# A change to a kernel

A Trainium2 kernel in Tile. Each change is traced through the code before it is run; then its result is given, and at the end why.

## The inputs

From the reference program:

~~~python
kernel_name = 'mk_seq_preln_d1_jaxref_r4_15a2a5'
~~~

The reference program's inputs, by name, type and shape:

~~~text
L0_attn_hidden_states: float32 [4, 1024, 512]
L0_attn_Wq: float32 [512, 2048]
L0_attn_Wk: float32 [512, 2048]
L0_attn_Wv: float32 [512, 2048]
L0_attn_conv_q: float32 [2048, 4]
L0_attn_conv_k: float32 [2048, 4]
L0_attn_conv_v: float32 [2048, 4]
L0_attn_Wf1: float32 [512, 128]
L0_attn_Wf2: float32 [128, 128]
L0_attn_Wb: float32 [512, 16]
L0_attn_A_log: float32 [16]
L0_attn_dt_bias: float32 [128]
L0_attn_Wg: float32 [512, 2048]
L0_attn_bg: float32 [2048]
L0_attn_norm_w: float32 [128]
L0_attn_Wo: float32 [2048, 512]
L0_ffn_gate_W: float32 [6, 512]
L0_ffn_W1: float32 [6, 512, 352]
L0_ffn_b1: float32 [6, 352]
L0_ffn_W2: float32 [6, 352, 512]
L0_ffn_b2: float32 [6, 512]
~~~

## The kernel

This version passes the check below. Parts that the changes do not touch are left out, as marked.

~~~python
from contextlib import ExitStack
import numpy as np
import concourse.bass as bass
import concourse.tile as tile
from concourse import mybir
from concourse._compat import with_exitstack
F32 = mybir.dt.float32
I32 = mybir.dt.int32
U32 = mybir.dt.uint32
AF = mybir.ActivationFunctionType
ALU = mybir.AluOpType
AX = mybir.AxisListType
PSUM = bass.MemoryType.PSUM
P = 128
D = 512
KC = D // P
DK = 128
NG = 8
NH = 4
SUB = 32
LEVELS = [64, 32, 16, 8, 4, 2, 1]
INNER = [16, 8, 4, 2, 1]
NF = len(LEVELS) + 2
TB = 256
CPB = TB // P
FF = 352
NFC = (FF + P - 1) // P
NE = 6
L2_EPS = 1e-6
LN_EPS = 1e-5
RMS_EPS = 1e-5
SCALE = DK ** -0.5
# ... lines 33 to 38 left out
    for half in LEVELS:
        mid = t // (2 * half) * (2 * half) + half
# ... lines 41 to 47 left out
    for half in INNER:
# ... lines 49 to 51 left out
    for half in INNER:
# ... lines 53 to 61 left out
    return np.concatenate([np.asarray(v, np.float32) for v in parts.values()], 1), at
CONSTS, AT = _constants()
# ... lines 64 to 88 left out
):
    nc = tc.nc
    B, T, _ = x.shape
    H = Wq.shape[1] // DK
    NCH = T // P
    NHG = H // NH
    NBLK = T // TB
    cp = ctx.enter_context(tc.tile_pool(name="cp", bufs=1))
    wp = ctx.enter_context(tc.tile_pool(name="wp", bufs=1))
    bp = ctx.enter_context(tc.tile_pool(name="bp", bufs=1))
    kp = ctx.enter_context(tc.tile_pool(name="kp", bufs=2))
    sp = ctx.enter_context(tc.tile_pool(name="sp", bufs=2))
    dp = ctx.enter_context(tc.tile_pool(name="dp", bufs=2, space=bass.MemoryType.DRAM))
    pc = ctx.enter_context(tc.tile_pool(name="pc", bufs=3, space=PSUM))
    pf_ = ctx.enter_context(tc.tile_pool(name="pf", bufs=5, space=PSUM))
    def chain_bank(name, shape):
        return pc.tile(shape, F32, tag="chain", name=name)
    def front_bank(name, shape):
        return pf_.tile(shape, F32, tag="front", name=name)
    bank = front_bank
    def later_half(ap, half, k=1):
        return ap.rearrange("p s (n two z) -> p s n two z", two=2, z=half)[:, :, :, k, :]
    def early_half(ap, half):
        return later_half(ap, half, 0)
    cst = cp.tile([P, CONSTS.shape[1]], F32, tag="cst", name="cst")
    nc.sync.dma_start(cst, consts)
    def const(k):
        return cst[:, AT[k][0] : AT[k][1]]
    ident = const("ident")
    spans = const("spans")
    keeps = {half: const(f"keep{half}").bitcast(U32) for half in INNER}
    lowers = {half: const(f"lower{half}").bitcast(U32) for half in INNER}
    eye = const("eye").bitcast(U32)
    eyef = const("eye")
    ones = const("ones")
    down = const("down")
    rows = const("rows")
    wb_sb = cp.tile([P, KC, H], F32, tag="wb", name="wb_sb")
    nc.sync.dma_start(wb_sb, Wb.rearrange("(kc p) n -> p kc n", p=P))
    wf1_sb = cp.tile([P, KC, DK], F32, tag="wf1", name="wf1_sb")
    nc.sync.dma_start(wf1_sb, Wf1.rearrange("(kc p) n -> p kc n", p=P))
    wf2_sb = cp.tile([P, H * NG], F32, tag="wf2", name="wf2_sb")
    nc.sync.dma_start(wf2_sb, Wf2)
    conv_sb = cp.tile([P, H, 3, 4], F32, tag="conv", name="conv_sb")
    nc.sync.dma_start(conv_sb, conv)
    dtb_sb = cp.tile([P, H * NG], F32, tag="dtb", name="dtb_sb")
    nc.sync.dma_start(dtb_sb, dt_bias.partition_broadcast(P))
    nega = cp.tile([P, H], F32, tag="nega", name="nega")
    nc.sync.dma_start(nega, A_log.partition_broadcast(P))
    nw_sb = cp.tile([P, 1], F32, tag="nw", name="nw_sb")
    nc.sync.dma_start(nw_sb, norm_w.rearrange("(p o) -> p o", o=1))
    gw_sb = cp.tile([P, KC, NE], F32, tag="gw", name="gw_sb")
    nc.sync.dma_start(gw_sb, gate_WT.rearrange("(kc p) n -> p kc n", p=P))
    b2_sb = cp.tile([NE, D], F32, tag="b2", name="b2_sb")
    nc.sync.dma_start(b2_sb, b2)
    nhalf = cp.tile([P, 8], F32, tag="nhalf", name="nhalf")
    nc.gpsimd.memset(nhalf, -0.5)
    phalf = cp.tile([P, 8], F32, tag="half", name="half")
    nc.gpsimd.memset(phalf, 0.5)
    zeroed = {}
    for nm, n_, shape in (
        ("aq", 2, [P, NH, P]), ("pairs", 2, [P, 2, NH, SUB]), ("XT", 2, [P, NH, P]), ("X", 1, [P, NH, P // 2]),
    ):
        zeroed[nm] = [cp.tile(shape, F32, tag=f"{nm}{i}", name=f"{nm}_{i}") for i in range(n_)]
        for t_ in zeroed[nm]:
            nc.gpsimd.memset(t_, 0.0)
    steps = {half: cp.tile([P, NH, SUB], F32, tag=f"step{half}", name=f"step{half}") for half in INNER}
    for half in INNER:
        nc.gpsimd.tensor_copy(steps[half], eyef[:, None, :].to_broadcast([P, NH, SUB]))
    nc.scalar.activation(nega, nega, AF.Exp)
    nc.vector.tensor_scalar(nega, nega, -1.0, None, ALU.mult)
    def normalised(src, dst, who):
        mv = sp.tile([P, NCH, 2], F32, tag="mv", name=f"mv_{who}")
        for c in range(NCH):
            st = sp.tile([P, 6], F32, tag="st", name=f"st_{who}_{c}")
            nc.vector.bn_stats(st, src[:, c, :])
            nc.vector.bn_aggr(mv[:, c, :], st)
        rstd = sp.tile([P, NCH], F32, tag="rstd", name=f"rstd_{who}")
        nc.gpsimd.tensor_scalar(rstd, mv[:, :, 1], LN_EPS, None, ALU.add)
        nc.gpsimd.tensor_tensor(rstd, rstd, nhalf[:, :NCH], ALU.pow)
        for c in range(NCH):
            xn = sp.tile([P, D], F32, tag="gt", name=f"xn_{who}_{c}")
            nc.vector.tensor_scalar(
                xn, src[:, c, :], mv[:, c, 0:1], rstd[:, c : c + 1], ALU.subtract, ALU.mult
            )
            pt = bank(f"pt_{who}_{c}", [P, KC, P])
            for kc in range(KC):
                nc.tensor.transpose(pt[:, kc, :], xn[:, kc * P : (kc + 1) * P], ident)
            nc.scalar.copy(dst[:, :, c * P : (c + 1) * P], pt)
    for b in range(B):
        xb = bp.tile([P, NCH, D], F32, tag="xb", name=f"xb_{b}")
# ... lines 180 to 182 left out
        hT = bp.tile([P, KC, T], F32, tag="hT", name=f"hT_{b}")
# ... lines 184 to 191 left out
        beta = bp.tile([P, NCH, H], F32, tag="beta", name=f"beta_{b}")
        nc.scalar.activation(beta, pbeta, AF.Exp, scale=-1.0)
        nc.vector.tensor_scalar(beta, beta, 1.0, None, ALU.add)
        nc.vector.reciprocal(beta, beta)
        f1T = sp.tile([P, T], F32, tag="fx", name=f"f1T_{b}")
# ... lines 197 to 205 left out
        GW = H * NG
        gs = bp.tile([P, NCH, GW], F32, tag="gs", name=f"gs_{b}")
# ... lines 208 to 220 left out
        u = sp.tile([P, NCH * GW], F32, tag="kx0", name=f"u_{b}", bufs=1)
        w = sp.tile([P, NCH * GW], F32, tag="kx3", name=f"w_{b}", bufs=1)
# ... lines 223 to 229 left out
        for c in range(NCH):
            gv = gs[:, c, :].rearrange("p (h g) -> p h g", g=NG)
            nc.gpsimd.tensor_tensor(gv, gv, nega[:, :, None].to_broadcast([P, H, NG]), ALU.mult)
        fd = dp.tile([NCH, GW, NF * P], F32, tag="fd", name=f"fd_{b}")
        for c in range(NCH):
            xs = sp.tile([P, NF, P], F32, tag="fx", name=f"xs_{b}_{c}")
            for f0 in range(0, NF, 3):
                px = bank(f"px_{b}_{c}_{f0}", [P, 3, P])
                nc.tensor.matmul(
                    px[:GW].rearrange("p l t -> p (l t)"), gs[:, c, :], spans[:, f0 * P : (f0 + 3) * P],
                    start=True, stop=True,
                )
                nc.scalar.activation(xs[:GW, f0 : f0 + 3, :], px[:GW], AF.Exp)
            nc.sync.dma_start(fd[c], xs[:GW].rearrange("p l t -> p (l t)"))
        weights = {}
        carries = {}
        blocks = {}
        fronts = {}
        def load_projections(hg):
            cols = slice(hg * NH * DK, (hg + 1) * NH * DK)
            for nm, src in (("wq", Wq), ("wk", Wk), ("wv", Wv)):
                t_ = wp.tile([P, KC, NH * DK], F32, tag=nm, name=f"{nm}_{b}_{hg}")
                nc.sync.dma_start(t_, src.rearrange("(kc p) n -> p kc n", p=P)[:, :, cols])
                weights[nm] = t_
        def load_gates(hg):
            cols = slice(hg * NH * DK, (hg + 1) * NH * DK)
            weights["wg"] = wp.tile([P, KC, NH * DK], F32, tag="wg", name=f"wg_{b}_{hg}")
            nc.sync.dma_start(weights["wg"], Wg.rearrange("(kc p) n -> p kc n", p=P)[:, :, cols])
            weights["bg"] = wp.tile([P, NH * DK], F32, tag="bg", name=f"bg_{b}_{hg}")
            nc.sync.dma_start(weights["bg"], bg[cols].partition_broadcast(P))
        def load_output(hg):
            weights["wo"] = wp.tile([P, NH, D], F32, tag="wo", name=f"wo_{b}_{hg}")
            nc.sync.dma_start(
                weights["wo"], Wo.rearrange("(h p) n -> p h n", p=P)[:, hg * NH : (hg + 1) * NH, :]
            )
        def project(hg, blk, heads):
# ... lines 266 to 268 left out
            if heads[0] == 0:
                if blk == 0:
                    load_projections(hg)
                    carries[hg, 0] = bp.tile([P, NH, 3, 3], F32, tag="carry", name=f"carry_{w_}", bufs=2)
                    nc.gpsimd.memset(carries[hg, 0], 0.0)
                if blk + 1 < NBLK:
                    carries[hg, blk + 1] = bp.tile(
                        [P, NH, 3, 3], F32, tag="carry", name=f"carry_{w_}_n", bufs=2
                    )
                blocks[hg, blk] = {
                    "qkv": [],
                    "ss": kp.tile([P, NH, CPB, 2], F32, tag="ss", name=f"ss_{w_}"),
                    "nk": kp.tile([P, CPB, NH], F32, tag="nk", name=f"nk_{w_}"),
                    "eq": kp.tile([P, CPB, NH], F32, tag="eq", name=f"eq_{w_}"),
                    "gam": kp.tile([P, CPB, NH], F32, tag="gam", name=f"gam_{w_}"),
                    "ngam": kp.tile([P, CPB, NH], F32, tag="ngam", name=f"ngam_{w_}"),
                }
            B_ = blocks[hg, blk]
            ss = B_["ss"]
            pair = kp.tile([P, 2, 3, TB], F32, tag="qkv", name=f"qkv_{w_}_{heads[0]}", bufs=3)
            B_["qkv"].append(pair)
            def squares(h, cv):
                sq = cv[:, 0:2, :]
                pss = front_bank(f"pss_{w_}_{h}", [P, CPB, 2])
                for c in range(CPB):
                    for s in range(2):
                        for a in range(0, P, SUB):
                            nc.tensor.matmul(
                                pss[a : a + SUB, c, s : s + 1], sq[:, s, c * P + a : c * P + a + SUB], ones,
                                start=True, stop=True, tile_position=(0, a),
                            )
                nc.vector.tensor_scalar(ss[:, h, :, :], pss, L2_EPS, None, ALU.add)
            late = None
            for hh, h in enumerate(heads):
                z = kp.tile([P, 3, TB + 3], F32, tag="z", name=f"z_{w_}_{h}")
                cv = kp.tile([P, 3, TB], F32, tag="cv", name=f"cv_{w_}_{h}", bufs=2)
                nc.gpsimd.tensor_copy(z[:, :, 0:3], carries[hg, blk][:, h, :, :])
                taps = conv_sb[:, h0 + h, :, :]
                for ss_ in ((0, 1), (2,)):
                    pz = front_bank(f"pz_{w_}_{h}_{ss_[0]}", [P, len(ss_), TB])
                    for s in ss_:
                        for kc in range(KC):
# ... lines 311 to 315 left out
                            if kc == 1:
                                yield
                        if s == ss_[-1]:
                            nc.scalar.copy(z[:, ss_[0] : ss_[-1] + 1, 3:], pz)
                            for s_ in ss_:
                                nc.scalar.activation(cv[:, s_, :], z[:, s_, 0:TB], AF.Copy, scale=taps[:, s_, 0:1])
                        yield
                    if late:
                        squares(*late)
                        late = None
                for k in range(1, 4):
                    for s in range(3):
                        nc.vector.scalar_tensor_tensor(
                            cv[:, s, :], z[:, s, k : k + TB], taps[:, s, k : k + 1], cv[:, s, :],
                            ALU.mult, ALU.add,
                        )
                if blk + 1 < NBLK:
                    nc.gpsimd.tensor_copy(carries[hg, blk + 1][:, h, :, :], z[:, :, TB:])
                nc.scalar.activation(pair[:, hh], cv, AF.Silu)
                nc.scalar.activation(cv[:, 0:2, :], pair[:, hh, 0:2, :], AF.Square)
                late = h, cv
            yield "late"
            squares(*late)
            if heads[-1] == NH - 1:
                hv = phalf.rearrange("p (a b) -> p a b", b=NH)
                nc.gpsimd.tensor_tensor(
                    B_["nk"], ss[:, :, :, 1].rearrange("p h c -> p c h"), hv, ALU.pow
                )
                nc.gpsimd.tensor_scalar(
                    B_["eq"], ss[:, :, :, 0].rearrange("p h c -> p c h"), RMS_EPS / SCALE ** 2, None, ALU.mult
                )
                nc.vector.reciprocal(B_["gam"], ss[:, :, :, 1].rearrange("p h c -> p c h"))
                nc.vector.tensor_mul(
                    B_["gam"], B_["gam"], beta[:, blk * CPB : (blk + 1) * CPB, h0 : h0 + NH]
                )
                nc.vector.tensor_scalar(B_["ngam"], B_["gam"], -1.0, None, ALU.mult)
        def front(hg, c):
            h0 = hg * NH
            w_ = f"{b}_{hg}_{c}"
            B_ = blocks[hg, c // CPB]
            cb = c % CPB
            tok = slice(cb * P, (cb + 1) * P)
            def head(h):
                return B_["qkv"][h // 2][:, h % 2]
            kq2 = sp.tile([P, NH, 2, P], F32, tag="kq2", name=f"kq2_{w_}")
            khT = sp.tile([P, NH, P], F32, tag="khT", name=f"khT_{w_}", bufs=1)
            eg = sp.tile([P, NH], F32, tag="eg", name=f"eg_{w_}")
            n_ = hg * NCH + c
            aq = zeroed["aq"][n_ % 2]
            U = {
                SUB // 2: sp.tile([P, NH, SUB], F32, tag="U16", name=f"U16_{w_}"),
                SUB: sp.tile([P, NH, SUB], F32, tag="U32", name=f"U32_{w_}"),
                P // 2: sp.tile([P, NH, P // 2], F32, tag="U64", name=f"U64_{w_}"),
# ... lines 369 to 372 left out
            def factors(p):
                fx[p] = sp.tile([P, 2, NF, P], F32, tag="fx", name=f"fx_{w_}_{p}")
                for hh in range(2):
                    g0 = (h0 + p * 2 + hh) * NG
                    nc.sync.dma_start(
                        fx[p][:, hh].rearrange("p l t -> p (l t)"),
                        fd[c, g0 : g0 + NG, None, :].to_broadcast([NG, DK // NG, NF * P]),
                    )
            def scaled(p):
                qk = B_["qkv"][p][:, :, :, tok]
                q, k = qk[:, :, 0, :], qk[:, :, 1, :]
                f_ = fx[p]
                nl = len(LEVELS)
                kx[p] = []
                for l0, l1 in ((0, 3), (3, nl)):
                    n = l1 - l0
                    kt = sp.tile([P, n, 2, 2, P], F32, tag=f"kx{l0}", name=f"kx_{w_}_{p}_{l0}", bufs=1)
                    for l in range(l0, l1):
                        kx[p].append(kt[:, l - l0])
                    for l in range(l0, l1):
                        half = LEVELS[l]
                        nc.vector.tensor_mul(
                            later_half(kx[p][l][:, 0], half), later_half(q, half), later_half(f_[:, :, l, :], half)
                        )
                    last = l1 == nl
                    n -= last
                    for hh in range(2):
                        nc.vector.tensor_mul(
                            kt[:, :n, 1, hh, :], k[:, hh, None, :].to_broadcast([P, n, P]),
                            f_[:, hh, l0 : l0 + n, :],
                        )
                    if last:
                        nc.vector.tensor_mul(
                            later_half(kx[p][nl - 1][:, 1], 1), later_half(k, 1), later_half(f_[:, :, nl - 1, :], 1)
                        )
                hs_ = slice(2 * p, 2 * p + 2)
                for hh in range(2):
                    nc.vector.tensor_mul(
                        kq2[:, 2 * p + hh, :, :], qk[:, hh, 0:2, :], f_[:, hh, nl, None, :].to_broadcast([P, 2, P])
                    )
                nc.vector.tensor_mul(khT[:, hs_, :], k, f_[:, :, nl + 1, :])
                nc.gpsimd.tensor_copy(eg[:, hs_], f_[:, :, nl, P - 1])
            pl = {}
            def products(h):
                if h == 0:
                    pl["in"] = front_bank(f"pin_{w_}", [P, 4, 2, NH, SUB // 2])
                    pl["mid"] = front_bank(f"pmid_{w_}", [P, 512])
                    pl["out"] = front_bank(f"pout_{w_}", [P, NH, 2, P // 2])
                one = pl["mid"][:, 0 : NH * SUB].rearrange("p (s h i) -> p s h i", s=2, h=NH)
                dg = pl["mid"][:, NH * SUB : 2 * NH * SUB].rearrange("p (h i) -> p h i", h=NH)
                mid = pl["mid"][:, 2 * NH * SUB :].rearrange("p (s h i) -> p s h i", s=2, h=NH)
                pl["views"] = one, dg, mid
                k = [t_[:, :, h % 2, :] for t_ in kx[h // 2]]
                nc.tensor.matmul(
                    pl["out"][:, h, :, :], k[0][:, 1, :], k[0][:, :, P // 2 :], start=True, stop=True
                )
                for a in range(0, P, 2 * SUB):
                    nc.tensor.matmul(
                        mid[a : a + SUB, :, h, :], k[1][:, 1, a : a + SUB],
                        k[1][:, :, a + SUB : a + 2 * SUB], start=True, stop=True,
                        tile_position=(0, a),
                    )
                for l in range(2, len(LEVELS)):
                    half = LEVELS[l]
                    for a in range(0, P, SUB):
                        out = pl["in"][a : a + SUB, l - 2, :, h, :] if half > 1 else one[a : a + SUB, :, h, :]
                        left = (
                            k[l][:, 1, a : a + SUB] if half > 1
                            else head(h)[:, 1, cb * P + a : cb * P + a + SUB]
                        )
                        nc.tensor.matmul(
                            out.rearrange("p s (n z) -> p s n z", z=half), left,
                            later_half(k[l][:, :, a : a + SUB], half), start=True, stop=True,
                            tile_position=(0, a),
                        )
                for a in range(0, P, SUB):
                    t_ = slice(cb * P + a, cb * P + a + SUB)
                    nc.tensor.matmul(
                        dg[a : a + SUB, h, :], head(h)[:, 1, t_], head(h)[:, 0, t_],
                        start=True, stop=True, tile_position=(0, a),
                    )
            def placed():
                one, dg, mid = pl["views"]
                flat = pairs.rearrange("p s h i -> p (s h) i")
                nc.vector.copy_predicated(
                    flat[:, :NH, :], eye[:, None, :].to_broadcast([P, NH, SUB]), dg
                )
                for l, half in enumerate(INNER):
                    src = pl["in"][:, l] if half > 1 else one
                    nc.vector.copy_predicated(
                        later_half(flat, half),
                        keeps[half][:, None, :].to_broadcast([P, 2 * NH, SUB // 2]).rearrange(
                            "p s (n z) -> p s n z", z=half
                        ),
                        src.rearrange("p s h (n z) -> p (s h) n z", z=half),
                    )
                h64 = P // 2
                nc.scalar.copy(aq[:h64, :, h64:], pl["out"][:h64, :, 0, :])
                nc.vector.tensor_mul(
                    U[h64][:h64], pl["out"][:h64, :, 1, :], ngam[:h64, :, None].to_broadcast([h64, NH, h64])
                )
                nc.vector.tensor_mul(
                    U[SUB // 2], pairs[:, 1, :, :], ngam[:, :, None].to_broadcast([P, NH, SUB])
                )
                for a in range(0, P, SUB):
                    r = slice(a, a + SUB)
                    g = ngam[r, :, None].to_broadcast([SUB, NH, SUB])
                    nc.scalar.copy(aq[r, :, r], pairs[r, 0, :, :])
                    if a % (2 * SUB) == 0:
                        nx = slice(a + SUB, a + 2 * SUB)
                        nc.scalar.copy(aq[r, :, nx], mid[r, 0, :, :])
                        nc.vector.tensor_mul(U[SUB][r], mid[r, 1, :, :], g)
            factors(0)
            factors(1)
            scaled(0)
            yield
            products(0)
            yield
            products(1)
            scaled(1)
            yield
            pv = front_bank(f"pv_{w_}", [P, NH, DK])
            for h in range(NH):
                nc.tensor.transpose(pv[:, h, :], head(h)[:, 2, tok], ident)
            vt = sp.tile([P, NH, DK], F32, tag="vt", name=f"vt_{w_}")
            nc.vector.tensor_mul(vt, pv, B_["nk"][:, cb, :, None].to_broadcast([P, NH, DK]))
            yield
            products(2)
            yield
            products(3)
            placed()
            yield
            pkh = front_bank(f"pkh_{w_}", [P, NH, DK])
            for h in range(NH):
                nc.tensor.transpose(pkh[:, h, :], khT[:, h, :], ident)
            kht = sp.tile([P, NH, DK], F32, tag="kht", name=f"kht_{w_}")
            nc.scalar.copy(kht, pkh)
            fronts[hg, c] = kq2, kht, eg, aq, U, vt, B_["gam"][:, cb, :], B_["eq"][:, cb, :]
            yield
        def gate(hg, c):
            w_ = f"{b}_{hg}_{c}"
            if c == 0:
                load_gates(hg)
            pgt = front_bank(f"pgt_{w_}", [P, NH * DK])
            for kc in range(KC):
                nc.tensor.matmul(
                    pgt, hT[:, kc, c * P : (c + 1) * P], weights["wg"][:, kc, :],
                    start=(kc == 0), stop=(kc == KC - 1),
                )
                if kc + 1 < KC:
                    yield
            gt = sp.tile([P, NH, DK], F32, tag="gt", name=f"gt_{w_}")
            gtf = gt.rearrange("p h v -> p (h v)")
            nc.vector.tensor_add(gtf, pgt, weights["bg"])
            nc.scalar.activation(gtf, gtf, AF.Silu)
            opened[hg, c] = gt
            yield
        state = {}
        opened = {}
        inverses = {}
        outputs = {}
        def inverse(hg, c):
            w_ = f"{b}_{hg}_{c}"
            U = fronts[hg, c][4]
            quads = range(0, P, SUB)
            xx = None
            for half in reversed(INNER):
                pn = chain_bank(f"pn_{w_}_{half}", [P, NH, SUB // 2])
                for h in range(NH):
                    for a in quads:
                        r = slice(a, a + SUB)
                        x_ = eyef[r, None, :] if xx is None else xx[r, 1, h : h + 1, :]
                        nc.tensor.matmul(
                            pn[r, h : h + 1, :].rearrange("p s (n z) -> p s n z", z=half), U[SUB // 2][r, h, :],
                            early_half(x_, half), start=True, stop=True, tile_position=(a, a),
                        )
                Q = steps[half]
                nc.vector.copy_predicated(
                    early_half(Q, half),
                    lowers[half][:, None, :].to_broadcast([P, NH, SUB // 2]).rearrange(
                        "p s (n z) -> p s n z", z=half
                    ),
                    pn.rearrange("p s (n z) -> p s n z", z=half),
                )
                yield
                px = chain_bank(f"pxx_{w_}_{half}", [P, 2, NH, SUB])
                for h in range(NH):
                    for a in quads:
                        r = slice(a, a + SUB)
                        xt = eyef[r, :] if xx is None else xx[r, 0, h, :]
                        nc.tensor.matmul(
                            px[r, 0, h, :], Q[r, h, :], xt, start=True, stop=True, tile_position=(a, a)
                        )
                        nc.tensor.matmul(
                            px[r, 1, h, :], xt, Q[r, h, :], start=True, stop=True, tile_position=(a, a)
                        )
                xx = sp.tile([P, 2, NH, SUB], F32, tag="xx", name=f"xx_{w_}_{half}")
                nc.scalar.copy(xx, px)
                yield
            XT = zeroed["XT"][(hg * NCH + c) % 2]
            X = zeroed["X"][0]
            h64 = P // 2
            for a in quads:
                r = slice(a, a + SUB)
                nc.gpsimd.tensor_copy(XT[r, :, r], xx[r, 0])
                if a < h64:
                    nc.gpsimd.tensor_copy(X[r, :, r], xx[r, 1])
            pn = chain_bank(f"pn_{w_}_{SUB}", [P, NH, SUB])
            n32 = sp.tile([P, NH, SUB], F32, tag="n32", name=f"n32_{w_}")
            pairs_ = [(slice(a, a + SUB), slice(a + SUB, a + 2 * SUB), a) for a in (0, h64)]
            for h in range(NH):
                for r, nx, a in pairs_:
                    nc.tensor.matmul(
                        pn[nx, h, :], U[SUB][r, h, :], xx[r, 1, h, :], start=True, stop=True,
                        tile_position=(a, a + SUB),
                    )
            for r, nx, a in pairs_:
                nc.scalar.copy(n32[nx], pn[nx])
            yield
            po = chain_bank(f"po32_{w_}", [P, NH, SUB])
            px = chain_bank(f"px32_{w_}", [P, NH, SUB])
            for h in range(NH):
                for r, nx, a in pairs_:
                    nc.tensor.matmul(
                        po[r, h, :], n32[nx, h, :], xx[nx, 0, h, :], start=True, stop=True,
                        tile_position=(a + SUB, a),
                    )
                r, nx, a = pairs_[0]
                nc.tensor.matmul(
                    px[nx, h, :], xx[nx, 0, h, :], n32[nx, h, :], start=True, stop=True,
                    tile_position=(SUB, SUB),
                )
            r, nx, a = pairs_[0]
            nc.scalar.copy(X[nx, :, r], px[nx])
            for r, nx, a in pairs_:
                nc.scalar.copy(XT[r, :, nx], po[r])
            yield
            pn = chain_bank(f"pn_{w_}_{h64}", [P, NH, h64])
            n64 = sp.tile([P, NH, h64], F32, tag="n64", name=f"n64_{w_}", bufs=1)
            for h in range(NH):
                nc.tensor.matmul(
                    pn[h64:, h, :], U[h64][:h64, h, :], X[:h64, h, :], start=True, stop=True,
                    tile_position=(0, h64),
                )
            nc.scalar.copy(n64[h64:], pn[h64:])
            yield
            po = chain_bank(f"po64_{w_}", [P, NH, h64])
            for h in range(NH):
                nc.tensor.matmul(
# ... lines 622 to 627 left out
        def chain(hg, c):
            w_ = f"{b}_{hg}_{c}"
            kq2, kht, eg, aq, U, vt, gam, eq = fronts.pop((hg, c))
            XT = inverses.pop((hg, c))
            gt = opened.pop((hg, c))
            S = state.pop(hg, None)
# ... lines 634 to 642 left out
            dl = sp.tile([P, NH, DK], F32, tag="dl", name=f"dl_{w_}", bufs=1)
# ... lines 644 to 653 left out
            if c + 1 < NCH:
# ... lines 655 to 657 left out
                Sn = sp.tile([P, NH, DK], F32, tag="S", name=f"S_{w_}")
# ... lines 659 to 666 left out
            ssy = sp.tile([P, NH], F32, tag="ssy", name=f"ssy_{w_}")
            y2 = sp.tile([P, DK], F32, tag="y2", name=f"y2_{w_}", bufs=1)
# ... lines 669 to 678 left out
            yT = sp.tile([P, NH, P], F32, tag="yT", name=f"yT_{w_}", bufs=1)
# ... lines 680 to 682 left out
        def output(hg, c):
            w_ = f"{b}_{hg}_{c}"
            yT = outputs.pop((hg, c))
            if c == 0:
                load_output(hg)
            pw = front_bank(f"pw_{w_}", [P, D])
            for h in range(NH):
                nc.tensor.matmul(pw, yT[:, h, :], weights["wo"][:, h, :], start=(h == 0), stop=(h == NH - 1))
                if h + 1 < NH:
                    yield
            nc.vector.tensor_add(xb[:, c, :], xb[:, c, :], pw)
            yield
        units = [(hg, c) for hg in range(NHG) for c in range(NCH)]
        blks = [(hg, blk) for hg in range(NHG) for blk in range(NBLK)]
        parts = [list(range(i * NH // CPB, (i + 1) * NH // CPB)) for i in range(CPB)]
        begun = {}
        def part_of_block(n):
            if n < len(blks) * CPB:
                yield from project(*blks[n // CPB], parts[n % CPB])
        def dense(n):
            if n >= 1:
                yield from output(*units[n - 1])
            p = part_of_block(n + 1 + CPB)
            for x in p:
                if x == "late":
                    break
                yield
            if 0 <= n + 1 < len(units):
                yield from gate(*units[n + 1])
            yield from p
        def of(make, n):
            return make(*units[n]) if 0 <= n < len(units) else iter(())
        def slot(n):
            d = dense(n)
            c_ = of(chain, n)
            f_ = begun.pop(n + 1, iter(()))
            i_ = None
            def step(g):
                next(g, None)
            def fill(k):
                for _ in range(k):
                    next(d, None)
            step(f_)
            step(f_)
            step(c_)
            fill(4)
            step(f_)
            fill(1)
            step(f_)
            step(f_)
            step(c_)
            fill(1)
            step(f_)
            fill(1)
            i_ = of(inverse, n + 1)
            for k in range(14):
                step(i_)
                fill(1)
                if k in (1, 3, 10):
                    step(c_)
                if k == 6 and 0 <= n + 2 < len(units):
                    begun[n + 2] = of(front, n + 2)
                    step(begun[n + 2])
            for g in (c_, f_, i_, d):
                for _ in g:
                    pass
        with tc.manual_schedule(engines={mybir.EngineType.PE}):
            for n in range(CPB):
                for _ in part_of_block(n):
                    pass
            for n in range(-2, len(units) + 1):
                slot(n)
        xT = bp.tile([P, KC, T], F32, tag="hT", name=f"xT_{b}")
        normalised(xb, xT, f"f{b}")
        mean = sp.tile([P, KC], F32, tag="mean", name=f"mean_{b}", bufs=1)
        nc.vector.tensor_reduce(mean, xT, AX.X, ALU.add)
        nc.vector.tensor_scalar(mean, mean, 1.0 / T, None, ALU.mult)
        meanx = sp.tile([P, KC, P], F32, tag="dl", name=f"meanx_{b}", bufs=1)
        nc.gpsimd.tensor_copy(meanx, mean[:, :, None].to_broadcast([P, KC, P]))
        plg = bank(f"plg_{b}", [P, NE])
        for kc in range(KC):
            nc.tensor.matmul(plg, meanx[:, kc, :], gw_sb[:, kc, :], start=(kc == 0), stop=(kc == KC - 1))
        def small(nm, n, dt=F32):
            return sp.tile([P, n], dt, tag=nm, name=f"{nm}_{b}", bufs=1)
        pr = small("pr", 8)
        nc.vector.memset(pr, -1.0)
        mx = small("mx", 1)
        nc.vector.tensor_reduce(mx, plg, AX.X, ALU.max, negate=True)
# ... lines 771 to 777 left out
        key = small("key", 8)
# ... lines 779 to 795 left out
        gT = sp.tile([8, P], F32, tag="gT", name=f"gT_{b}", bufs=1)
# ... lines 797 to 799 left out
        for k in range(2):
# ... lines 801 to 811 left out
            w1 = wp.tile([P, KC, FF], F32, tag=("wq", "wk")[k], name=f"w1_{b}_{k}")
            w2 = wp.tile([P, NFC, D], F32, tag=("wv", "wg")[k], name=f"w2_{b}_{k}")
# ... lines 814 to 832 left out
        for n0 in range(0, T, 512):
            nn = min(512, T - n0)
            hid = []
            for k, (w1, w2, b1c) in enumerate(experts):
                hk = sp.tile([P, NFC, 512], F32, tag="fx", name=f"hs_{b}_{n0}_{k}")
# ... lines 838 to 848 left out
            for c in range(n0 // P, (n0 + nn) // P):
# ... lines 850 to 856 left out
                ot = sp.tile([P, D], F32, tag="gt", name=f"ot_{b}_{c}")
                nc.vector.tensor_add(ot, pf, xb[:, c, :])
                nc.sync.dma_start(out[b, c * P : (c + 1) * P, :], ot)
_ORDER = [
# ... lines 861 to 863 left out
def laid_out(i):
    def taps(w):
        return np.asarray(w).reshape(-1, P, 4).transpose(1, 0, 2)
    a = {n: i["L0_attn_" + n] for n in ("Wq", "Wk", "Wv", "Wf1", "Wf2", "Wb", "A_log", "dt_bias", "Wg", "bg", "norm_w", "Wo")}
    a["x"] = i["L0_attn_hidden_states"]
    a["conv"] = np.stack([taps(i["L0_attn_conv_" + s]) for s in "qkv"], axis=2)
    a["gate_WT"] = np.asarray(i["L0_ffn_gate_W"]).T
    for n in ("W1", "b1", "W2", "b2"):
        a[n] = i["L0_ffn_" + n]
    a["consts"] = CONSTS
    return {n: np.ascontiguousarray(a[n]) for n in _ORDER}
def kernel(**inputs):
# ... lines 876 to 879 left out
    for name, a in laid_out(inputs).items():
        arrays[f"in_{name}_dram"] = a
        args.append(nc.dram_tensor(f"in_{name}_dram", a.shape, mybir.dt.from_np(a.dtype), kind="ExternalInput").ap())
    shape = arrays["in_x_dram"].shape
    args.append(nc.dram_tensor("out_0_dram", shape, F32, kind="ExternalOutput").ap())
# ... lines 885 to 889 left out
~~~

## The check

Each version is built for the chip and then run in the instruction-level simulator with its race detector on. The run must end, and the outputs must be finite and agree with the reference within bounds. A version can fail by a data race, a semaphore race, a deadlock, NaN or inf, wrong values, a read of memory that it has not written, or a refusal by the build. The simulator fills memory that was never written with NaN and refuses most reads of bytes that still belong to an earlier tile. Tile gives a tile its slot at its first write; tiles of one tag take their slots in the order in which the code first writes them, while other ready work may be reordered; a deadlock over slots is found when the kernel is built.

## Change 1, to the kernel above

~~~diff
--- before.py
+++ after.py
@@ -155,6 +155,8 @@
     steps = {half: cp.tile([P, NH, SUB], F32, tag=f"step{half}", name=f"step{half}") for half in INNER}
     for half in INNER:
         nc.gpsimd.tensor_copy(steps[half], eyef[:, None, :].to_broadcast([P, NH, SUB]))
+    first = cp.tile([P, NH, SUB], F32, tag="first", name="first")
+    nc.gpsimd.tensor_copy(first, eyef[:, None, :].to_broadcast([P, NH, SUB]))
     nc.scalar.activation(nega, nega, AF.Exp)
     nc.vector.tensor_scalar(nega, nega, -1.0, None, ALU.mult)
     def normalised(src, dst, who):
@@ -245,6 +247,7 @@
         carries = {}
         blocks = {}
         fronts = {}
+        normed = []
         def load_projections(hg):
             cols = slice(hg * NH * DK, (hg + 1) * NH * DK)
             for nm, src in (("wq", Wq), ("wk", Wk), ("wv", Wv)):
@@ -287,18 +290,31 @@
             ss = B_["ss"]
             pair = kp.tile([P, 2, 3, TB], F32, tag="qkv", name=f"qkv_{w_}_{heads[0]}", bufs=3)
             B_["qkv"].append(pair)
-            def squares(h, cv):
-                sq = cv[:, 0:2, :]
-                pss = front_bank(f"pss_{w_}_{h}", [P, CPB, 2])
-                for c in range(CPB):
-                    for s in range(2):
-                        for a in range(0, P, SUB):
-                            nc.tensor.matmul(
-                                pss[a : a + SUB, c, s : s + 1], sq[:, s, c * P + a : c * P + a + SUB], ones,
-                                start=True, stop=True, tile_position=(0, a),
-                            )
-                nc.vector.tensor_scalar(ss[:, h, :, :], pss, L2_EPS, None, ALU.add)
-            late = None
+            def squares(cvs):
+                pss = front_bank(f"pss_{w_}_{heads[0]}", [P, len(heads), CPB, 2])
+                for hh, cv in enumerate(cvs):
+                    for c in range(CPB):
+                        for s in range(2):
+                            for a in range(0, P, SUB):
+                                nc.tensor.matmul(
+                                    pss[a : a + SUB, hh, c, s : s + 1], cv[:, s, c * P + a : c * P + a + SUB],
+                                    ones, start=True, stop=True, tile_position=(0, a),
+                                )
+                nc.vector.tensor_scalar(ss[:, heads[0] : heads[-1] + 1], pss, L2_EPS, None, ALU.add)
+                if heads[-1] == NH - 1:
+                    hv = phalf.rearrange("p (a b) -> p a b", b=NH)
+                    nc.gpsimd.tensor_tensor(
+                        B_["nk"], ss[:, :, :, 1].rearrange("p h c -> p c h"), hv, ALU.pow
+                    )
+                    nc.gpsimd.tensor_scalar(
+                        B_["eq"], ss[:, :, :, 0].rearrange("p h c -> p c h"), RMS_EPS / SCALE ** 2, None, ALU.mult
+                    )
+                    nc.vector.reciprocal(B_["gam"], ss[:, :, :, 1].rearrange("p h c -> p c h"))
+                    nc.vector.tensor_mul(
+                        B_["gam"], B_["gam"], beta[:, blk * CPB : (blk + 1) * CPB, h0 : h0 + NH]
+                    )
+                    nc.vector.tensor_scalar(B_["ngam"], B_["gam"], -1.0, None, ALU.mult)
+            cvs = []
             for hh, h in enumerate(heads):
                 z = kp.tile([P, 3, TB + 3], F32, tag="z", name=f"z_{w_}_{h}")
                 cv = kp.tile([P, 3, TB], F32, tag="cv", name=f"cv_{w_}_{h}", bufs=2)
@@ -320,9 +336,6 @@
                             for s_ in ss_:
                                 nc.scalar.activation(cv[:, s_, :], z[:, s_, 0:TB], AF.Copy, scale=taps[:, s_, 0:1])
                         yield
-                    if late:
-                        squares(*late)
-                        late = None
                 for k in range(1, 4):
                     for s in range(3):
                         nc.vector.scalar_tensor_tensor(
@@ -333,22 +346,9 @@
                     nc.gpsimd.tensor_copy(carries[hg, blk + 1][:, h, :, :], z[:, :, TB:])
                 nc.scalar.activation(pair[:, hh], cv, AF.Silu)
                 nc.scalar.activation(cv[:, 0:2, :], pair[:, hh, 0:2, :], AF.Square)
-                late = h, cv
-            yield "late"
-            squares(*late)
-            if heads[-1] == NH - 1:
-                hv = phalf.rearrange("p (a b) -> p a b", b=NH)
-                nc.gpsimd.tensor_tensor(
-                    B_["nk"], ss[:, :, :, 1].rearrange("p h c -> p c h"), hv, ALU.pow
-                )
-                nc.gpsimd.tensor_scalar(
-                    B_["eq"], ss[:, :, :, 0].rearrange("p h c -> p c h"), RMS_EPS / SCALE ** 2, None, ALU.mult
-                )
-                nc.vector.reciprocal(B_["gam"], ss[:, :, :, 1].rearrange("p h c -> p c h"))
-                nc.vector.tensor_mul(
-                    B_["gam"], B_["gam"], beta[:, blk * CPB : (blk + 1) * CPB, h0 : h0 + NH]
-                )
-                nc.vector.tensor_scalar(B_["ngam"], B_["gam"], -1.0, None, ALU.mult)
+                cvs.append(cv)
+            normed.append(lambda: squares(cvs))
+            yield
         def front(hg, c):
             h0 = hg * NH
             w_ = f"{b}_{hg}_{c}"
@@ -413,8 +413,8 @@
                 nc.vector.tensor_mul(khT[:, hs_, :], k, f_[:, :, nl + 1, :])
                 nc.gpsimd.tensor_copy(eg[:, hs_], f_[:, :, nl, P - 1])
             pl = {}
-            def products(h):
-                if h == 0:
+            def products(p):
+                if p == 0:
                     pl["in"] = front_bank(f"pin_{w_}", [P, 4, 2, NH, SUB // 2])
                     pl["mid"] = front_bank(f"pmid_{w_}", [P, 512])
                     pl["out"] = front_bank(f"pout_{w_}", [P, NH, 2, P // 2])
@@ -422,35 +422,32 @@
                 dg = pl["mid"][:, NH * SUB : 2 * NH * SUB].rearrange("p (h i) -> p h i", h=NH)
                 mid = pl["mid"][:, 2 * NH * SUB :].rearrange("p (s h i) -> p s h i", s=2, h=NH)
                 pl["views"] = one, dg, mid
-                k = [t_[:, :, h % 2, :] for t_ in kx[h // 2]]
-                nc.tensor.matmul(
-                    pl["out"][:, h, :, :], k[0][:, 1, :], k[0][:, :, P // 2 :], start=True, stop=True
-                )
-                for a in range(0, P, 2 * SUB):
-                    nc.tensor.matmul(
-                        mid[a : a + SUB, :, h, :], k[1][:, 1, a : a + SUB],
-                        k[1][:, :, a + SUB : a + 2 * SUB], start=True, stop=True,
-                        tile_position=(0, a),
-                    )
-                for l in range(2, len(LEVELS)):
-                    half = LEVELS[l]
-                    for a in range(0, P, SUB):
-                        out = pl["in"][a : a + SUB, l - 2, :, h, :] if half > 1 else one[a : a + SUB, :, h, :]
-                        left = (
-                            k[l][:, 1, a : a + SUB] if half > 1
-                            else head(h)[:, 1, cb * P + a : cb * P + a + SUB]
-                        )
-                        nc.tensor.matmul(
-                            out.rearrange("p s (n z) -> p s n z", z=half), left,
-                            later_half(k[l][:, :, a : a + SUB], half), start=True, stop=True,
-                            tile_position=(0, a),
-                        )
-                for a in range(0, P, SUB):
-                    t_ = slice(cb * P + a, cb * P + a + SUB)
-                    nc.tensor.matmul(
-                        dg[a : a + SUB, h, :], head(h)[:, 1, t_], head(h)[:, 0, t_],
-                        start=True, stop=True, tile_position=(0, a),
-                    )
+                work = {a: [] for a in range(0, P, SUB)}
+                for hh in range(2):
+                    h = 2 * p + hh
+                    k = [t_[:, :, hh, :] for t_ in kx[p]]
+                    for a in work:
+                        r = slice(a, a + SUB)
+                        t_ = slice(cb * P + a, cb * P + a + SUB)
+                        if a < P // 2:
+                            work[a].append((pl["out"][r, h, :, :], k[0][:, 1, r], k[0][:, :, P // 2 :]))
+                        if a % (2 * SUB) == 0:
+                            work[a].append((mid[r, :, h, :], k[1][:, 1, r], k[1][:, :, a + SUB : a + 2 * SUB]))
+                        for l in range(2, len(LEVELS)):
+                            half = LEVELS[l]
+                            out = pl["in"][r, l - 2, :, h, :] if half > 1 else one[r, :, h, :]
+                            work[a].append((
+                                out.rearrange("p s (n z) -> p s n z", z=half),
+                                k[l][:, 1, r] if half > 1 else head(h)[:, 1, t_],
+                                later_half(k[l][:, :, r], half),
+                            ))
+                        work[a].append((dg[r, h, :], head(h)[:, 1, t_], head(h)[:, 0, t_]))
+                spent = {a: 0 for a in work}
+                while any(work.values()):
+                    a = min((a for a in work if work[a]), key=lambda a: spent[a])
+                    o, l_, r_ = work[a].pop(0)
+                    spent[a] += int(np.prod(o.shape[1:]))
+                    nc.tensor.matmul(o, l_, r_, start=True, stop=True, tile_position=(0, a))
             def placed():
                 one, dg, mid = pl["views"]
                 flat = pairs.rearrange("p s h i -> p (s h) i")
@@ -487,8 +484,8 @@
             scaled(0)
             yield
             products(0)
-            yield
-            products(1)
+            while normed:
+                normed.pop(0)()
             scaled(1)
             yield
             pv = front_bank(f"pv_{w_}", [P, NH, DK])
@@ -497,9 +494,7 @@
             vt = sp.tile([P, NH, DK], F32, tag="vt", name=f"vt_{w_}")
             nc.vector.tensor_mul(vt, pv, B_["nk"][:, cb, :, None].to_broadcast([P, NH, DK]))
             yield
-            products(2)
-            yield
-            products(3)
+            products(1)
             placed()
             yield
             pkh = front_bank(f"pkh_{w_}", [P, NH, DK])
@@ -541,7 +536,7 @@
                 for h in range(NH):
                     for a in quads:
                         r = slice(a, a + SUB)
-                        x_ = eyef[r, None, :] if xx is None else xx[r, 1, h : h + 1, :]
+                        x_ = eyef[r, None, :] if xx is None else xx[1][r, h : h + 1, :]
                         nc.tensor.matmul(
                             pn[r, h : h + 1, :].rearrange("p s (n z) -> p s n z", z=half), U[SUB // 2][r, h, :],
                             early_half(x_, half), start=True, stop=True, tile_position=(a, a),
@@ -555,35 +550,44 @@
                     pn.rearrange("p s (n z) -> p s n z", z=half),
                 )
                 yield
+                if half == 1:
+                    nc.vector.copy_predicated(
+                        later_half(first, 1),
+                        keeps[1][:, None, :].to_broadcast([P, NH, SUB // 2]).rearrange("p s (n z) -> p s n z", z=1),
+                        later_half(U[SUB // 2], 1),
+                    )
+                    xx = first, Q
+                    continue
                 px = chain_bank(f"pxx_{w_}_{half}", [P, 2, NH, SUB])
                 for h in range(NH):
                     for a in quads:
                         r = slice(a, a + SUB)
-                        xt = eyef[r, :] if xx is None else xx[r, 0, h, :]
+                        xt = xx[0][r, h, :]
                         nc.tensor.matmul(
                             px[r, 0, h, :], Q[r, h, :], xt, start=True, stop=True, tile_position=(a, a)
                         )
                         nc.tensor.matmul(
                             px[r, 1, h, :], xt, Q[r, h, :], start=True, stop=True, tile_position=(a, a)
                         )
-                xx = sp.tile([P, 2, NH, SUB], F32, tag="xx", name=f"xx_{w_}_{half}")
-                nc.scalar.copy(xx, px)
+                xt_ = sp.tile([P, 2, NH, SUB], F32, tag="xx", name=f"xx_{w_}_{half}")
+                nc.scalar.copy(xt_, px)
+                xx = xt_[:, 0], xt_[:, 1]
                 yield
             XT = zeroed["XT"][(hg * NCH + c) % 2]
             X = zeroed["X"][0]
             h64 = P // 2
             for a in quads:
                 r = slice(a, a + SUB)
-                nc.gpsimd.tensor_copy(XT[r, :, r], xx[r, 0])
+                nc.gpsimd.tensor_copy(XT[r, :, r], xx[0][r])
                 if a < h64:
-                    nc.gpsimd.tensor_copy(X[r, :, r], xx[r, 1])
+                    nc.gpsimd.tensor_copy(X[r, :, r], xx[1][r])
             pn = chain_bank(f"pn_{w_}_{SUB}", [P, NH, SUB])
             n32 = sp.tile([P, NH, SUB], F32, tag="n32", name=f"n32_{w_}")
             pairs_ = [(slice(a, a + SUB), slice(a + SUB, a + 2 * SUB), a) for a in (0, h64)]
             for h in range(NH):
                 for r, nx, a in pairs_:
                     nc.tensor.matmul(
-                        pn[nx, h, :], U[SUB][r, h, :], xx[r, 1, h, :], start=True, stop=True,
+                        pn[nx, h, :], U[SUB][r, h, :], xx[1][r, h, :], start=True, stop=True,
                         tile_position=(a, a + SUB),
                     )
             for r, nx, a in pairs_:
@@ -594,12 +598,12 @@
             for h in range(NH):
                 for r, nx, a in pairs_:
                     nc.tensor.matmul(
-                        po[r, h, :], n32[nx, h, :], xx[nx, 0, h, :], start=True, stop=True,
+                        po[r, h, :], n32[nx, h, :], xx[0][nx, h, :], start=True, stop=True,
                         tile_position=(a + SUB, a),
                     )
                 r, nx, a = pairs_[0]
                 nc.tensor.matmul(
-                    px[nx, h, :], xx[nx, 0, h, :], n32[nx, h, :], start=True, stop=True,
+                    px[nx, h, :], xx[0][nx, h, :], n32[nx, h, :], start=True, stop=True,
                     tile_position=(SUB, SUB),
                 )
             r, nx, a = pairs_[0]
@@ -702,14 +706,9 @@
         def dense(n):
             if n >= 1:
                 yield from output(*units[n - 1])
-            p = part_of_block(n + 1 + CPB)
-            for x in p:
-                if x == "late":
-                    break
-                yield
+            yield from part_of_block(n + 1 + CPB)
             if 0 <= n + 1 < len(units):
                 yield from gate(*units[n + 1])
-            yield from p
         def of(make, n):
             return make(*units[n]) if 0 <= n < len(units) else iter(())
         def slot(n):
@@ -723,24 +722,22 @@
                 for _ in range(k):
                     next(d, None)
             step(f_)
-            step(f_)
             step(c_)
             fill(4)
             step(f_)
             fill(1)
             step(f_)
-            step(f_)
             step(c_)
             fill(1)
             step(f_)
-            fill(1)
+            fill(2)
             i_ = of(inverse, n + 1)
-            for k in range(14):
+            for k in range(13):
                 step(i_)
                 fill(1)
-                if k in (1, 3, 10):
+                if k in (1, 3, 9):
                     step(c_)
-                if k == 6 and 0 <= n + 2 < len(units):
+                if k == 5 and 0 <= n + 2 < len(units):
                     begun[n + 2] = of(front, n + 2)
                     step(begun[n + 2])
             for g in (c_, f_, i_, d):
~~~

### Trace

1. Hunks in order.
 - New constant tile `first` [P, NH, SUB] in `cp`, filled by GpSimd.
 - New list `normed`.
 - `squares` now takes both heads of a part, writes one `pss` bank (tag "front"), and absorbs the nk/eq/gam/ngam block.
 - The inline `squares(*late)` calls go. `project` now ends with `normed.append(lambda: squares(cvs))`.
 - `products(p)` covers two heads, keeps four work lists by row group `a`, and splits the "out" product into two 32-row pieces.
 - `front` drains `normed` after `products(0)`.
 - `inverse` makes `xx` a pair of APs, and level half=1 skips its `px` and uses `first, Q`.
 - `dense` loses the "late" split. `slot` has fewer steps, and its k thresholds move.

2. The `first` tile. It costs 4*32*4 = 512 bytes per partition, which is small growth. `reversed(INNER)` begins at half=1, where `xx is None`. The old code computed `px[0] = Q.T @ I` and `px[1] = Q` there. Q is the identity plus selected entries of `pn = U.T`, so Q.T is the identity plus entries of U in the odd columns of the even rows. The new `copy_predicated` writes `later_half(first, 1)` from `later_half(U[16], 1)` under `keeps[1]`. All three views have shape [P, 4, 16, 1], and the operands are in SBUF. The mask contents are in `_constants`, left out. `keeps` already selects the later-half entries of pair matrices in `placed`, so the use is consistent. Diagonal entries outside the mask stay from the fill.

3. Lifetime of `first` and `steps[1]`. They are read by half=2's `pn` and `px`, and next written by the following unit's half=1. These are tracked tile accesses, so the write waits on the reads. `xx[0][r, h, :]` and `xx[1][r, h : h + 1, :]` have the old shapes. No fault here.

4. `products(p)`. For p=0, h=0 and 1; for p=1, h=2 and 3. `kx[p]` is written by `scaled(p)` before each call. "out" now gets rows 0-31 and 32-63 only. `placed` reads `pl["out"][:h64]` and nothing above, so the missing rows 64-127 are never read. Output groups use disjoint columns within a bank and quadrant, and each matmul is a complete start/stop group, so a cleared bit loses nothing. Each output starts at partition `a` with `tile_position=(0, a)`. All have row tile 0, so no two row tiles meet in a bank. The work lists shrink by one each trip, so the Python loop ends.

5. Batched `squares`. `pss` is [P, 2, 2, 2] and `ss[:, heads[0] : heads[-1] + 1]` is [P, 2, CPB, 2]; these match. `cv[:, s, ...]` for s=0, 1 is the squared q and k. Each closure holds the `cvs` of its own generator call. The factors nk, gam and ngam are produced by the closure of the block's second part. Does `vt` read nk too early? In slot n, `front(n+1)` pops part n+2 before the next step reads nk. For an even chunk c, part c+1 is exactly n+2. Order of definition is right in steady state.

6. How long do the squares stay deferred at the start? `parts` = [[0, 1], [2, 3]], CPB = 2. The prologue `for n in range(CPB)` runs parts 0 and 1 completely, so `normed` has two closures and nothing pops them. Next is `slot(-2)`. Its `dense(-2)` calls `part_of_block(n + 1 + CPB)` = `part_of_block(1)`. Index 1 is below `len(blks) * CPB`, so part 1 is projected a second time. Call that 1'. The final `for g in (c_, f_, i_, d)` drains it. A third closure is appended.

7. First pop. `begun[0]` is created in slot(-2) at k=5 and stepped once: `factors`, `scaled(0)`. The drain loop `f_` in slot(-2) is the empty iterator. The first `products(0)` and `while normed` therefore run in slot(-1). On PE, whose order is fixed by `tc.manual_schedule`, the sequence is: pz of part 0, pz of part 1, pz of part 1', `products(0)`, squares 0, squares 1, squares 1'.

8. Slots of `cv`: bufs=2. Part 0 writes cv1 and cv2. Part 1 needs cv3 and cv4, and 1' needs cv5 and cv6. The release of cv1 depends on all its accessors, including the matmuls of squares 0. So the first write of cv3, `nc.scalar.activation(cv[:, s_, :], z[:, s_, 0:TB], AF.Copy, ...)`, waits for squares 0 on PE. In the old code those squares stood inside part 0's own instructions, before part 1 was done.

9. Slots of `z`: pool `kp`, bufs=2. z1 and z2 are released once cv1 and cv2 are computed, so z3 and z4 are filled and part 1's pz banks are emptied. But z3 is still to be read by the blocked activation into cv3, and z4 by the one into cv4. z5, for head 2 of 1', has no slot. Its first write is `nc.gpsimd.tensor_copy(z[:, :, 0:3], ...)`, and it waits for z3 or z4.

10. Front banks: five. PE writes pz for 1': two tiles (s 0, 1 and s 2) for each of two heads, that is pz5a, pz5b, pz6a, pz6b. Each is emptied only by `nc.scalar.copy(z[...], pz)` into z5 or z6, which have no slot. Four banks stay held. PE can still issue these matmuls, as four fit in five.

11. `products(0)` then needs three banks: pout, pmid and pin. `work[0]` starts with "out", which takes the fifth bank. The "mid" matmul or any "in" matmul needs a sixth. Its wait is on a pz bank, which waits on z5, which waits on z3, which waits on cv3, which waits on cv1, which waits on squares 0, which stands after `products(0)` on PE. The cycle is closed.

12. Can another order avoid it? The front banks are first written in code order, and other engines' freedom does not help, since every wait in step 11 is on a slot or on PE. Could 1' be absent? Lines 266 to 268 of `project` are left out; the printed call with index 1 has no guard. Without 1', parts 0 and 1 alone would get through: z3 and z4 have slots, no pz bank stays held, and squares 0 is reached.

13. Why did the passing code survive the duplicate? Each `squares` came at most one head later, so cv freed itself. The pair tile of 1' is read only by its own Square and is then free for part 2.

14. Steady state. In slot n the pop in the second step of `front(n+1)` precedes part n+3's pz matmuls, so cv would turn over. The fault is confined to the start.

15. Weighing: numerics and shapes hold in steps 2 to 5. The start-up cycle of step 11 holds on every schedule that keeps PE's code order, and it comes before any output. The forecast is a slot deadlock found at build, with the left-out lines of `project` as the only doubt.

Verdict before the run: it deadlocks (chance of passing: 7 in 100).

### Result

The version deadlocked.

~~~text
DeadlockException: Deadlock detected!
Tile pr_1_42711 (needed by I-42712, InstMemset from kernel.py::765) is waiting for a slot of tag 'pr' of pool 'sp' (bufs=1); all of that tag's slots are held by pr_0_21275.
Tile wq_0_1_4667 (needed by I-4668, InstDMACopy from kernel.py::255) is waiting for a slot of tag 'wq' of pool 'wp' (bufs=1); all of that tag's slots are held by wq_0_0_399.
Tile wk_0_1_4669 (needed by I-4670, InstDMACopy from kernel.py::255) is waiting for a slot of tag 'wk' of pool 'wp' (bufs=1); all of that tag's slots are held by wk_0_0_401.
Tile wv_0_1_4671 (needed by I-4672, InstDMACopy from kernel.py::255) is waiting for a slot of tag 'wv' of pool 'wp' (bufs=1); all of that tag's slots are held by wv_0_0_403.
Tile wg_0_1_6433 (needed by I-6434, InstDMACopy from kernel.py::260) is waiting for a slot of tag 'wg' of pool 'wp' (bufs=1); all of that tag's slots are held by wg_0_0_1144.
Tile bg_0_1_6435 (needed by I-6436, InstDMACopy from kernel.py::262) is waiting for a slot of tag 'bg' of pool 'wp' (bufs=1); all of that tag's slots are held by bg_0_0_1146.
Tile wo_0_1_7233 (needed by I-7234, InstDMACopy from kernel.py::265) is waiting for a slot of tag 'wo' of pool 'wp' (bufs=1); all of that tag's slots are held by wo_0_0_2067.
Tile xb_1_21566 (needed by I-21567, InstDMACopy from kernel.py::184) is waiting for a slot of tag 'xb' of pool 'bp' (bufs=1); all of that tag's slots are held by xb_0_130.
Tile cv_0_0_0_2_484 (needed by I-496, InstActivation from kernel.py::337) is waiting for a slot of tag 'cv' of pool 'kp' (bufs=2); all of that tag's slots are held by cv_0_0_0_0_415, cv_0_0_0_1_449.
Tile z_0_0_0_2_552 (needed by I-554, InstTensorCopy from kernel.py::321) is waiting for a slot of tag 'z' of pool 'kp' (bufs=2); all of that tag's slots are held by z_0_0_0_2_483, z_0_0_0_3_517.
[cut]
~~~

## Trying a fix

Steps 6 to 11 found it. `cv_0_0_0_2_484` is head 2 of part 1, waiting on part 0's tiles; `z_0_0_0_2_552` is part 1', behind `z_0_0_0_2_483` and `z_0_0_0_3_517`. The prologue must run its deferred squares on PE before part 1'. The message is cut.

~~~diff
--- before.py
+++ after.py
@@ -748,4 +748,6 @@
                 for _ in part_of_block(n):
                     pass
+                while normed:
+                    normed.pop(0)()
             for n in range(-2, len(units) + 1):
                 slot(n)
~~~

With squares 0 and 1 ahead of part 1' on PE, both `cv` slots turn over, the `z` slots follow, and the four pz banks empty before `products(0)` needs three. Only the closure of 1' remains for `front(0)`, popped before part 2 is projected; it rewrites nk and gam with equal values. Each `pss` is one short-lived front bank. The main risk is a wrong value or race that the deadlock hid, in `first` or the batched products. Chance of passing: 85 in 100.

The patched version passed the check.

The run confirms that draining `normed` after each prologue part frees the start-up; the patched version was not run on a chip. It cures the fault. "must run its deferred squares" is too strong: by the slot counts, part 0's squares alone would do, or dropping the repeat. The prologue parts lose their deferral; later parts keep it. The code still projects part 1 twice, a place to mend.

## Why change 1 failed

The deciding rule is that a slot is freed only after the last access to its tile, here by a reader. Here that reader stands on PE, in the order fixed by `tc.manual_schedule`, behind an instruction whose own wait leads back to that slot. The passing kernel ran `squares(*late)` inside each part, so the duplicate part was harmless there.

On a chip. The build stops while the instructions are being ordered, so no program exists and nothing reaches a chip.

The trace in hindsight. The forecast was right, and steps 6 to 11 decided it.

One detail of step 6 is false: the final `for g in (c_, f_, i_, d)` does not drain the repeated part. By the printed yields, part 1' yields 13 times, six per head and once at the end, and `slot(-2)` makes 8 fills before its k loop, so the third closure is appended at the fill of k=4. That is before `begun[0]` is created, so the PE order of step 7 stands.

Step 12 left open whether lines left out of `project` guard against the repeat; the two z tiles of head 2 in the message settle that they do not. The front-bank count of step 11 is not in the printed part of the message, so it stays likely. Step 12's claim that the deferral without the repeat would get through is not run. Step 14's steady-state claim is supported by the patched version, which keeps the deferral there.

To carry over. When the last reader of a rotating tile is deferred on an engine with manual order, count from the first prologue trip how many producers are issued before the reader, against every tag's bufs. Include parts the prologue and the first slot both issue. A count above `bufs` is a fault only when the wait for the slot holds up something that the reader itself must wait for; otherwise the producers merely wait until the reader has run.
